# State-space mixer, cross-attention and quantised gated feed-forward layer over tokens

A Trainium2 kernel in raw Bass, and a series of changes to it. Each change is traced through the code, then its result is given.

The program runs four phases in turn, `heads`, `mixer`, `cross` and `ffn`, each with one instruction stream per engine. In `ffn`, the sync program loads six parameter arrays and then streams groups of 512 tokens into the two halves of `xin`. Vector and Scalar turn the integer weights into `w`, `wh`, `wl` and `w_d`; for each group Tensor transposes the input, forms gate and up products in PSUM for six chunks of the 704 hidden columns, and accumulates the down product in `b_o`. Scalar applies the Silu, Vector multiplies gate and up and does the layer normalisation, and Pool raises the variance to the power -0.5. Named semaphores such as `par`, `con`, `hid`, `var` and `pw` order every hand-over, with the waits inside the group loop counted from the group and chunk indices.

## The inputs

The reference program's inputs, by name, type and shape:

~~~text
x: float32 [64, 64, 256]
ctx_1024: float32 [64, 64, 128]
fside_BxSx2_0: float32 [64, 64, 2]
L0_attn_norm_w: float32 [256]
L0_attn_in_proj_w: float32 [6448, 256]
L0_attn_conv_w: float32 [3072, 4]
L0_attn_conv_b: float32 [3072]
L0_attn_dt_bias: float32 [48]
L0_attn_A_log: float32 [48]
L0_attn_D_param: float32 [48]
L0_attn_inner_norm_w: float32 [3072]
L0_attn_out_proj_w: float32 [256, 3072]
L0_attn_conv_state: float32 [1, 3072, 3]
L0_attn_ssm_state: float32 [1, 48, 128, 64]
L0_xattn_Wq: float32 [256, 256]
L0_xattn_Wkv: float32 [128, 512]
L0_xattn_Wout: float32 [256, 256]
L0_xattn_bout: float32 [256]
L0_ffn_wq_gate: int32 [704, 256]
L0_ffn_s_gate: float32 [704]
L0_ffn_wq_up: int32 [704, 256]
L0_ffn_s_up: float32 [704]
L0_ffn_wq_down: int32 [256, 704]
L0_ffn_s_down: float32 [256]
~~~

## The kernel

This version passes the check below. Parts that the changes do not touch are left out, as marked.

~~~python
import concourse.bass as bass
from concourse import mybir
from contextlib import ExitStack
F32 = mybir.dt.float32
F32R = mybir.dt.float32r
I32 = mybir.dt.int32
ALU = mybir.AluOpType
ACT = mybir.ActivationFunctionType
AX = mybir.AxisListType
P = 128
SEQS, S, D = 64, 64, 256
TOKENS = SEQS * S
KT = D // P
GT = 512
GROUPS = TOKENS // GT
TILES = GT // P
HEADS, HP, N = 48, 64, 128
INNER = HEADS * HP
PAIRS = HEADS // 2
TAPS = 4
BATCH = 6
RMS_EPS = 1e-5
LN_EPS = 1e-5
R_MOV, R_STA = 4, 16
R_ALL = R_MOV + R_STA + S
C_W, C_CB, C_IW, C_CS, C_EDGE, C_N = 0, 4, 5, 6, 9, 12
HL_STEPS = 5
ROW_DMAS = 16
LN_STEPS = 8 + 2 * TILES
AFTER_INTRA, AFTER_OUT, AFTER_SUMS = 3, (5, 8), 12
PEEL = 4
AUX = 2 * N + HEADS
def pools(nc, ctx):
    def sb(name, shape, dt=F32):
        return ctx.enter_context(nc.sbuf_tensor(name, shape, dt))
    def ps(name, shape=(P, 512)):
        return ctx.enter_context(nc.psum_tensor(name, list(shape), F32))
    def sem(name):
        return ctx.enter_context(nc.semaphore(name))
    return sb, ps, sem
def spread(ap, axis, n):
    ap = ap.unsqueeze(axis)
    shape = list(ap.shape)
    shape[axis] = n
    return ap.to_broadcast(shape)
# ... lines 46 to 61 left out
def heads(nc, tables, x, aux_w, dt_par, norm_w, chan_par, d_rows, wout, x_t, c_t, g_mat, mov_rows, sta_rows,
# ... lines 63 to 65 left out
    with ExitStack() as ctx:
# ... lines 67 to 114 left out
        def _(sp):
            for dst, src in ((ident[:], k_ident), (reset[:], k_reset), (norm_c[:], norm_w), (aux_raw[:], aux_w),
                             (dtp[:], dt_par)):
                sp.dma_start(dst, src).then_inc(s["par"], 16)
            def at(dram, g):
                return dram[bass.ds(g, 1)].squeeze(0)
            def store_rows(g, q):
                def part(hh, n):
                    return rows[hh * PAIRS:(hh + 1) * PAIRS, q, n].bitcast(F32)
# ... lines 124 to 133 left out
            def body(r, i, q, a, b, c):
# ... lines 135 to 138 left out
                if r == 0:
                    for dst, src in ((par[:, :, 0:C_EDGE], chan_par), (d_all[:], d_rows.partition_broadcast(P)),
                                     (eye2[:], k_eye2), (raw_mov[:], k_mov), (raw_sta[:], k_sta), (raw_sel[:], k_sel)):
                        sp.dma_start(dst, src).then_inc(s["tab_in"], 16)
                if r == 1:
                    sp.dma_start(tables["wo"][:], wout).then_inc(s["wo_in"], 16)
# ... lines 145 to 162 left out
        def _(pool):
            pool.memset(mhalf[:], -0.5).then_inc(s["fill"], 1)
            pool.memset(tables["ones"][:], 1.0).then_inc(s["fill"], 1)
            pool.wait_ge(s["fill"], 2)
            def body(r, i, q, a, b, c):
                if a:
                    pool.wait_ge(s["rs"], i + 1)
                    pool.tensor_tensor(rstd[:, q], rstd[:, q], mhalf[:], ALU.pow).then_inc(s["pw"], 1)
                    if r >= 2:
                        pool.wait_ge(s["p_aux"], 3 * (i - 1))
                    for kt in range(KT):
                        pool.wait_ge(s["xt"], KT * i + kt + 1)
                        pool.wait_ge(s["xh"], KT * i + kt + 1)
                        pool.tensor_tensor(xl[:, q, kt], xt[:, q, kt], xh[:, q, kt].bitcast(F32), ALU.subtract
                                           ).then_inc(s["xl"], 1)
            rounds(pool, body)
        @block.scalar
        def _(act):
            act.wait_ge(s["par"], 16 * 5)
            act.activation(aux_hi[:], aux_raw[:], ACT.Copy).then_inc(s["con_act"], 1)
            act.activation(a_neg[:], dtp[:, 1:2], ACT.Exp).then_inc(s["con_act"], 1)
            def body(r, i, q, a, b, c):
                if a:
                    act.wait_ge(s[f"in{q}"], 8 * (i - q) + 16)
                    if r >= 1:
                        act.wait_ge(s["rs"], i)
                    for t in range(TILES):
                        act.activation(squares[:, t], xa[:, q, t], ACT.Square, accum_out=ss[:, q, t:t + 1]
                                       ).then_inc(s["sq"], 1)
                if c:
                    m = i - 2
                    act.wait_ge(s["v"], m + 1)
                    if r >= 3:
                        act.wait_ge(s["dt"], 2 * m)
                    act.activation(dt[:], v[:, q], ACT.Abs).then_inc(s["sp"], 1)
                    act.wait_ge(s["sp"], 3 * m + 1)
                    act.activation(dt[:], dt[:], ACT.Exp, scale=-1.0).then_inc(s["sp"], 1)
                    act.wait_ge(s["sp"], 3 * m + 2)
                    act.activation(dt[:], dt[:], ACT.Ln, bias=1.0).then_inc(s["sp"], 1)
                if a:
                    act.wait_ge(s["t_x"], i + 1)
                    if r >= 2:
                        act.wait_ge(s["xl"], KT * (i - 1))
                        act.wait_ge(s[f"xt_out{q}"], 8 * (i - q))
                    for kt in range(KT):
                        act.activation(xt[:, q, kt], b_t[kt][:], ACT.Copy, scale=norm_c[:, kt:kt + 1]
                                       ).then_inc(s["xt"], 1)
                if c:
                    act.wait_ge(s["cum"], m + 1)
                    if r >= 3:
                        act.wait_ge(s["ec_hl"], 2 * m)
                    act.activation(ecs[:], cum[:], ACT.Exp).then_inc(s["ecs"], 1)
                if b:
                    act.wait_ge(s["p_aux"], 3 * i)
                    if r >= 2:
                        act.wait_ge(s["p_g"], i - 1)
                    act.activation(b_sb[:], b_b[:], ACT.Copy).then_inc(s["bc"], 1)
                    if r >= 3:
                        act.wait_ge(s[f"cg_out{1 - q}"], 16 * (i - 2 + q))
                    act.activation(c_sb[:, 1 - q], b_c[:], ACT.Copy).then_inc(s["bc"], 1)
            rounds(act, body)
        @block.vector
        def _(dve):
            dve.wait_ge(s["con_act"], 2)
            dve.tensor_tensor(aux_lo[:], aux_raw[:], aux_hi[:].bitcast(F32), ALU.subtract).then_inc(s["con"], 1)
            dve.tensor_scalar(a_neg[:], a_neg[:], -1.0, None, ALU.mult).then_inc(s["con"], 1)
            dve.wait_ge(s["con"], 2)
            n_tab = [0]
            def made(ins):
# ... lines 232 to 250 left out
            def body(r, i, q, a, b, c):
# ... lines 252 to 255 left out
                if a:
                    dve.wait_ge(s["pw"], i + 1)
                    if r >= 1:
                        dve.wait_ge(s["t_x"], i)
                    for t in range(TILES):
                        dve.tensor_scalar(xs[:, t], xa[:, q, t], rstd[:, q, t:t + 1], None, ALU.mult
                                          ).then_inc(s["xs"], 1)
                if c:
                    dve.wait_ge(s["sp"], 3 * (m + 1))
                    dve.scalar_tensor_tensor(dt[:], v[:, q], 0.0, dt[:], ALU.max, ALU.add).then_inc(s["dt"], 1)
                    dve.wait_ge(s["dt"], 2 * m + 1)
                    dve.tensor_scalar(dt[:], dt[:], a_neg[:], None, ALU.mult).then_inc(s["dt"], 1)
                    dve.wait_ge(s["dt"], 2 * m + 2)
                    if r >= 3:
                        dve.wait_ge(s["ecs"], m)
                    dve.tensor_tensor_scan(cum[:], reset[:], dt[:], 0.0, ALU.mult, ALU.add).then_inc(s["cum"], 1)
                if a:
                    dve.wait_ge(s["t_x"], i + 1)
                    if r >= 2:
                        dve.wait_ge(s["p_aux"], 3 * (i - 1))
# ... lines 276 to 292 left out
                if b:
                    dve.wait_ge(s["p_aux"], 3 * (i - 1) + 1)
                    if r >= 3:
                        dve.wait_ge(s["sp"], 3 * (i - 2))
                    dve.tensor_scalar(v[:, 1 - q], b_dt[0:HEADS, :], dtp[:, 0:1], None, ALU.add).then_inc(s["v"], 1)
                    dve.wait_ge(s["p_g"], i)
                    if r >= 3:
                        dve.wait_ge(s[f"cg_out{1 - q}"], 16 * (i - 2 + q))
# ... lines 301 to 308 left out
        def _(pe):
            pe.wait_ge(s["par"], 16 * 5)
            pe.wait_ge(s["con"], 2)
            def body(r, i, q, a, b, c):
                if a:
                    if r >= 1:
                        pe.wait_ge(s["xt"], KT * i)
                    for t in range(TILES):
                        pe.wait_ge(s["xs"], TILES * i + t + 1)
                        for kt in range(KT):
                            last = pe.transpose(b_t[kt][:, t * P:(t + 1) * P], xs[:, t, kt * P:(kt + 1) * P], ident[:])
                    last.then_inc(s["t_x"], 1)
                if b:
                    pe.wait_ge(s["xl"], KT * i)
                    for n, (bank, lo, size) in enumerate(((b_dt, 2 * N, HEADS), (b_b, 0, N), (b_c, N, N))):
                        if r >= 2:
                            if n == 0:
                                pe.wait_ge(s["v"], i - 1)
                            else:
                                pe.wait_ge(s["bc"], 2 * (i - 1))
                        parts = [(w[:, kt, lo:lo + size], xv[:, 1 - q, kt]) for kt in range(KT)
                                 for w, xv in ((aux_hi, xh), (aux_hi, xl), (aux_lo, xh))]
                        split_product(pe, bank[0:size, :], parts).then_inc(s["p_aux"], 1)
                    pe.wait_ge(s["bc"], 2 * i)
                    if r >= 2:
                        pe.wait_ge(s["g"], 2 * (i - 1))
                    for t in range(TILES):
                        ts = slice(t * P, (t + 1) * P)
                        last = pe.matmul(b_g[:, ts], b_sb[:, ts], c_sb[:, 1 - q, ts], start=True, stop=True)
                    last.then_inc(s["p_g"], 1)
            rounds(pe, body)
def mixer(nc, tables, x, pair_w, x1, x_t, c_t, g_mat, mov_rows, sta_rows, ec_rows):
    xg = x.rearrange("(g t p) d -> g p t d", p=P, t=TILES)
    x1g = x1.rearrange("(g t p) d -> g p t d", p=P, t=TILES)
    with ExitStack() as ctx:
# ... lines 344 to 384 left out
        def groups(eng, body):
            body(0, 0)
            with eng.Fori(1, GROUPS) as g:
                body(1, g)
        @block.sync
        def _(sp):
            def store(g):
                sp.wait_ge(s["ln_done"], TILES * (g + 1))
                sp.dma_start(x1g[bass.ds(g, 1)].squeeze(0), xo[:]).then_inc(s["out_st"], 16)
            def body(r, g):
                def of_group(dram):
                    return dram[bass.ds(g, 1)].squeeze(0)
# ... lines 397 to 407 left out
                for dst, src in ((x_raw[:], x_t), (c_raw[:], c_t), (g_raw[:], g_mat)):
                    sp.dma_start(dst, of_group(src)).then_inc(s["raw_in"], 16)
                for b in range(PAIRS // BATCH):
                    q = b % 2
# ... lines 412 to 443 left out
        def _(pool):
            pool.memset(mb[:], 0.0).then_inc(s["fill"], 1)
            pool.memset(mhalf[:], -0.5).then_inc(s["fill"], 1)
            pool.wait_ge(s["fill"], 2)
            def sumsq(g, k, q, last=False):
                pool.wait_ge(s["act_sq"], g * PAIRS + k + 1)
# ... lines 450 to 568 left out
        def _(dve):
# ... lines 570 to 584 left out
            def normalise(g):
                dve.wait_ge(s["sum_pe"], g + 1)
                dve.wait_ge(s["x_in"], 16 * (g + 1))
                la = 0
                def step(ins):
                    nonlocal la
                    la += 1
                    ins.then_inc(s["ln_a"], 1)
                def upto():
                    dve.wait_ge(s["ln_a"], LN_STEPS * g + la)
                step(dve.tensor_scalar(ry[:], b_y[:, 0:TILES], 1.0 / INNER, RMS_EPS, ALU.mult, ALU.add))
                upto()
                step(dve.tensor_scalar(r1[:], xa[:], 2.0, None, ALU.mult))
                upto()
                dve.wait_ge(s["pool_pow"], 2 * g + 1)
                for t in range(TILES):
                    step(dve.scalar_tensor_tensor(r1[:, t], b_out[t // 2][:, (t % 2) * D:(t % 2) * D + D],
                                                  ry[:, t:t + 1], r1[:, t], ALU.mult, ALU.add))
                upto()
                for t in range(TILES):
                    step(dve.bn_stats(st6[:, t], r1[:, t]))
                upto()
                step(dve.tensor_tensor(mv[:, :, 0], st6[:, :, 1], st6[:, :, 4], ALU.add))
                step(dve.tensor_tensor(mv[:, :, 1], st6[:, :, 1], st6[:, :, 4], ALU.subtract))
                step(dve.tensor_tensor(mv[:, :, 2], st6[:, :, 2], st6[:, :, 5], ALU.add))
                upto()
                step(dve.tensor_scalar(mv[:, :, 0], mv[:, :, 0], 0.5, None, ALU.mult))
                step(dve.tensor_tensor(mv[:, :, 1], mv[:, :, 1], mv[:, :, 1], ALU.mult))
                step(dve.tensor_scalar(mv[:, :, 2], mv[:, :, 2], 1.0 / D, LN_EPS, ALU.mult, ALU.add))
                upto()
                dve.scalar_tensor_tensor(rl[:], mv[:, :, 1], 0.25, mv[:, :, 2], ALU.mult, ALU.add
                                         ).then_inc(s["var_done"], 1)
                dve.wait_ge(s["pool_pow"], 2 * g + 2)
                for t in range(TILES):
                    dve.tensor_scalar(xo[:, t], r1[:, t], mv[:, t, 0:1], rl[:, t:t + 1], ALU.subtract,
                                      ALU.mult).then_inc(s["ln_done"], 1)
                assert la == LN_STEPS
            def body(r_g, g):
# ... lines 623 to 630 left out
                for i, (raw, hi, lo) in enumerate(((x_raw, xh, xl), (c_raw, ch, cl))):
                    dve.tensor_copy(hi[:], raw[:]).then_inc(s["hl"], 1)
                    dve.wait_ge(s["hl"], HL_STEPS * g + 2 * (i + 1))
                    dve.tensor_tensor(lo[:], raw[:], hi[:].bitcast(F32), ALU.subtract).then_inc(s["hl"], 1)
                def weights_lo(k, q):
                    dve.wait_ge(s["w_hi"], g * PAIRS + k + 1)
# ... lines 637 to 697 left out
        def _(pe):
# ... lines 699 to 701 left out
            xparts = [(xh[:, kt], xl[:, kt]) for kt in range(KT)]
            pe.wait_ge(s["fill"], 2)
            def intra(g, k, q):
                n = g * PAIRS + k
# ... lines 706 to 802 left out
X_HEADS, XD, CTX = 32, 8, 128
CT = D // P
NT = TOKENS // P
DVE_PT = 3
LN_T = 6
# ... lines 808 to 810 left out
ROUND = 12582912.0
def cross(nc, x1, ctx_in, pos, wq, wkv, wout, bout, x2, k_ident, k_freq, k_heads, k_ones4):
    x1t = x1.rearrange("(t p) d -> t p d", p=P)
    ctt = ctx_in.rearrange("(t p) d -> t p d", p=P)
    x2t = x2.rearrange("(t p) d -> t p d", p=P)
    with ExitStack() as ctx:
# ... lines 817 to 868 left out
        def _(sp):
            for dst, src in ((ident[:], k_ident), (freq[:], k_freq), (heads4[:], k_heads), (ones4[:], k_ones4),
                             (wq_s[:], wq.rearrange("(k p) n -> p k n", p=P)), (wkv_s[:], wkv),
                             (wo_s[:], wout.rearrange("(k p) n -> p k n", p=P)),
                             (bo_s[:], bout.partition_broadcast(P)),
                             (pos_s[:], pos.rearrange("(t p) a -> p t a", p=P))):
                sp.dma_start(dst, src).then_inc(s["par"], 16)
            def store(m, q):
                sp.wait_ge(s["xo"], m + 1)
                sp.dma_start(x2t[bass.ds(m, 1)].squeeze(0), xo[:, q]).then_inc(s[f"out{q}"], 16)
            def body(r, i, q, a, b, c):
                if a:
                    if r >= 2:
                        sp.wait_ge(s["t_x"], i - 1)
                        sp.wait_ge(s["xb"], i - 1)
                    sp.dma_start(xin[:, q], x1t[bass.ds(i, 1)].squeeze(0)).then_inc(s[f"in{q}"], 16)
                    sp.dma_start(cin[:, q], ctt[bass.ds(i, 1)].squeeze(0)).then_inc(s[f"in{q}"], 16)
                if r >= 3:
                    store(i - 3, 1 - q)
            rounds(sp, body)
            store(NT - 1, 1)
            for q in range(2):
                sp.wait_ge(s[f"out{q}"], 16 * (NT // 2))
        @block.gpsimd
        def _(pool):
            pool.memset(v4[:], 0.0).then_inc(s["fill"], 1)
            pool.memset(mhalf[:], -0.5).then_inc(s["fill"], 1)
            pool.wait_ge(s["fill"], 2)
            pool.wait_ge(s["par"], 16 * 9)
            def body(r, i, q, a, b, c):
                if a:
                    pool.wait_ge(s["ropet"], i + 1)
                    pool.wait_ge(s["ropeu"], 2 * (i + 1))
                    if r >= 2:
                        pool.wait_ge(s["p_t"], i - 1)
                    pool.tensor_tensor(rqk[:, q], rt[:, q].rearrange("p h a b -> p (h a b)"),
                                       ru[:, q].rearrange("p h a b -> p (h a b)"), ALU.add).then_inc(s["rope2"], 1)
                if c:
                    pool.wait_ge(s["var"], i - 1)
                    pool.tensor_tensor(rl[:], rl[:], mhalf[:], ALU.pow).then_inc(s["pw"], 1)
                if a:
                    pool.wait_ge(s[f"in{q}"], 16 * (i - q) + 32)
                    if r >= 2:
                        pool.wait_ge(s["ln"], LN_T * (i - 2) + 1)
                    pool.tensor_tensor(xb[:, q], xin[:, q], bo_s[:], ALU.add).then_inc(s["xb"], 1)
            rounds(pool, body)
        @block.scalar
        def _(act):
            act.wait_ge(s["trig_dve"], TRIG_STEPS)
            act.activation(trig[:, 1], ang[:], ACT.Sin).then_inc(s["trig_act"], 1)
            act.activation(trig[:, 0], red[:], ACT.Sin).then_inc(s["trig_act"], 1)
            def body(r, i, q, a, b, c):
                if a:
                    act.wait_ge(s["t_x"], i + 1)
                    if r >= 2:
                        act.wait_ge(s["p_v"], i - 1)
                    act.activation(xT[:, q], b_tx[:, 0:3 * P], ACT.Copy).then_inc(s["act_x"], 1)
                    act.activation(cdup[:, q], spread(b_tx[:, 2 * P:3 * P].rearrange("p (b k) -> p b k", b=2), 2, 2),
                                   ACT.Copy).then_inc(s["act_cd"], 1)
                if b:
                    n = i - 1
                    for r4 in range(4):
                        act.wait_ge(s["sub"], 4 * n + r4 + 1)
                        act.activation(pr[:, r4], pr[:, r4], ACT.Exp, scale=XD ** -0.5).then_inc(s["ex"], 1)
                if a:
                    act.wait_ge(s["p_v"], i + 1)
                    if r >= 2:
                        act.wait_ge(s["p_pv"], i - 1)
                    for seq in range(2):
                        for hp in range(2):
                            h = slice(hp * S, hp * S + S)
                            act.activation(v4[h, q, seq, :, :, hp * XD:(hp + 1) * XD],
                                           b_v[h, seq * D:(seq + 1) * D].rearrange(
                                               "p (g r h d) -> p g r h d", g=8, r=2, h=2)[:, :, :, hp],
                                           ACT.Copy).then_inc(s["v4"], 1)
                if b:
                    for r4 in range(DVE_PT):
                        act.wait_ge(s["p_pt"], 4 * n + r4 + 1)
                        if r4 == 0 and r >= 2:
                            act.wait_ge(s["p_pv"], n)
                        act.activation(pT[:, r4], b_s[r4][:].rearrange("p (n t) -> p n t", t=P),
                                       ACT.Copy).then_inc(s["pt_act"], 1)
                if a:
                    act.wait_ge(s["kbd"], i + 1)
                    if r >= 2:
                        act.wait_ge(s["p_s"], 4 * (i - 1))
                    act.activation(qT[:, q], b_t[:, 0:CT * P].rearrange("p (c t) -> p c t", c=CT),
                                   ACT.Copy).then_inc(s["act_q"], 1)
            rounds(act, body)
        @block.vector
        def _(dve):
            n_trig = [0]
            def trig_step(ins):
                ins.then_inc(s["trig_dve"], 1)
                n_trig[0] += 1
                dve.wait_ge(s["trig_dve"], n_trig[0])
            dve.wait_ge(s["par"], 16 * 9)
            trig_step(dve.tensor_tensor(ang[:].rearrange("p t (a f) -> p (t a) f", f=2),
                                        spread(pos_s[:].rearrange("p t a -> p (t a)"), 2, 2),
# ... lines 968 to 974 left out
            dve.wait_ge(s["trig_act"], 2)
            dve.tensor_scalar(trig[:, 2], trig[:, 1], -1.0, None, ALU.mult).then_inc(s["trig_dve"], 1)
            dve.wait_ge(s["trig_dve"], n_trig[0] + 1)
            assert n_trig[0] == TRIG_STEPS
# ... lines 979 to 989 left out
            def keys(r, i, q):
# ... lines 991 to 993 left out
                dve.tensor_tensor(kbd[:, q], spread(b_t[:, CT * P:2 * CT * P].rearrange("p (c k) -> p c k", k=S), 2, 4),
                                  spread(heads4[:], 1, 2 * CT), ALU.mult).then_inc(s["kbd"], 1)
            def maxima(r, n):
                def subtract(r4):
# ... lines 998 to 1000 left out
                    dve.tensor_tensor(pr[:, r4], b_s[r4][:].rearrange("p (h k) -> p h k", k=S),
                                      spread(mx[:, r4], 2, S), ALU.subtract).then_inc(s["sub"], 1)
                for r4 in range(4):
                    dve.wait_ge(s["p_s"], 4 * n + r4 + 1)
# ... lines 1005 to 1015 left out
            def normalise(n):
                dve.wait_ge(s["p_pv"], n + 1)
                dve.reciprocal(rec[:], b_v[:, CT * P:2 * CT * P]).then_inc(s["rec"], 1)
                dve.wait_ge(s["rec"], n + 1)
                dve.tensor_tensor(aT[:], b_v[:, 0:CT * P], rec[:], ALU.mult).then_inc(s["at"], 1)
            def finish(r, m, q):
                dve.wait_ge(s["p_out"], m + 1)
                dve.tensor_tensor(r1[:], b_tx[:, 0:D], xb[:, q], ALU.add).then_inc(s["ln"], 1)
                layernorm_tile(dve, s, m, r1, st6, mv, rl)
                dve.wait_ge(s["pw"], m + 1)
                if r >= 4:
                    dve.wait_ge(s[f"out{q}"], 8 * (m - q))
                dve.tensor_scalar(xo[:, q], r1[:], mv[:, 0:1], rl[:], ALU.subtract, ALU.mult).then_inc(s["xo"], 1)
            def body(r, i, q, a, b, c):
                if c:
# ... lines 1031 to 1043 left out
        def _(pe):
            pe.wait_ge(s["par"], 16 * 9)
            pe.wait_ge(s["fill"], 2)
            def transpose_in(r, i, q):
                pe.wait_ge(s[f"in{q}"], 16 * (i - q) + 32)
                if r >= 3:
                    pe.wait_ge(s["ln"], LN_T * (i - 3) + 1)
                for c in range(CT):
                    pe.transpose(b_tx[:, c * P:(c + 1) * P], xin[:, q, c * P:(c + 1) * P], ident[:])
                pe.transpose(b_tx[:, 2 * P:3 * P], cin[:, q], ident[:]).then_inc(s["t_x"], 1)
            def scores(r, n, q):
                pe.wait_ge(s["act_q"], n + 1)
# ... lines 1056 to 1069 left out
            def project(r, i, q):
                pe.wait_ge(s["act_x"], i + 1)
                if r >= 1:
                    pe.wait_ge(s["ropeu"], 2 * i)
# ... lines 1074 to 1087 left out
            def out_proj(m, a):
# ... lines 1089 to 1091 left out
                else:
                    pe.wait_ge(s["ln"], LN_T * (m - 1) + 1)
                for c in range(CT):
                    last = pe.matmul(b_tx[:, 0:D], aT[:, c * P:(c + 1) * P], wo_s[:, c], start=c == 0, stop=c == CT - 1)
# ... lines 1096 to 1103 left out
            def transpose_qk(r, i, q):
# ... lines 1105 to 1108 left out
                for c in range(2 * CT):
                    last = pe.transpose(b_t[:, c * P:(c + 1) * P], rqk[:, q, c * P:(c + 1) * P], ident[:])
                last.then_inc(s["p_t"], 1)
            def attend(n, q, a):
# ... lines 1113 to 1141 left out
TRIG_STEPS = 10
def layernorm_tile(dve, s, i, r1, st6, mv, rl):
    n = LN_T * i
    dve.wait_ge(s["ln"], n + 1)
    dve.bn_stats(st6[:], r1[:]).then_inc(s["ln"], 1)
    dve.wait_ge(s["ln"], n + 2)
    dve.tensor_tensor(mv[:, 0:2], st6[:, 1:3], st6[:, 4:6], ALU.add).then_inc(s["ln"], 1)
    dve.tensor_tensor(mv[:, 2:3], st6[:, 1:2], st6[:, 4:5], ALU.subtract).then_inc(s["ln"], 1)
    dve.wait_ge(s["ln"], n + 4)
    dve.tensor_scalar(mv[:, 0:1], mv[:, 0:1], 0.5, None, ALU.mult).then_inc(s["ln"], 1)
    dve.tensor_tensor(mv[:, 2:3], mv[:, 2:3], mv[:, 2:3], ALU.mult).then_inc(s["ln"], 1)
    dve.wait_ge(s["ln"], n + 6)
    dve.tensor_scalar(rl[:], mv[:, 1:2], 1.0 / D, LN_EPS, ALU.mult, ALU.add).then_inc(s["lnb"], 1)
    dve.wait_ge(s["lnb"], i + 1)
    dve.scalar_tensor_tensor(rl[:], mv[:, 2:3], 0.25, rl[:], ALU.mult, ALU.add).then_inc(s["var"], 1)
HID = 704
HC = (HID + P - 1) // P
AHEAD = 2
def ffn(nc, x2, wg, wu, wd, sc, sdown, out, k_ident):
    x2g = x2.rearrange("(g t p) d -> g p t d", p=P, t=TILES)
    og = out.rearrange("(g t p) d -> g p t d", p=P, t=TILES)
    with ExitStack() as ctx:
        sb, ps, sem = pools(nc, ctx)
        ident = sb("f_ident", [P, P])
        raw = sb("f_raw", [P, KT, 2, HID], I32)
        w = sb("f_w", [P, KT, 2, HID])
        wh = sb("f_wh", [P, KT, 2, HID], F32R)
        wl = sb("f_wl", [P, KT, 2, HID], F32R)
        raw_d = sb("f_rawdown", [P, HC, D], I32)
        w_d = sb("f_wdown", [P, HC, D])
        scl = sb("f_scl", [P, 2, HC])
        sd = sb("f_sdown", [P, D])
        mhalf = sb("f_mhalf", [P, TILES])
        xin = sb("f_xin", [P, 2, TILES, D])
        xh = sb("f_xh", [P, 2, KT, GT], F32R)
        xl = sb("f_xl", [P, 2, KT, GT], F32R)
        sg = sb("f_sg", [P, 2, GT])
        hid = sb("f_hid", [P, 2, GT])
        r1 = sb("f_r1", [P, TILES, D])
        st6 = sb("f_st6", [P, TILES, 6])
        mv = sb("f_mv", [P, TILES, 3])
        rl = sb("f_rl", [P, TILES])
        xo = sb("f_xo", [P, TILES, D])
        b_t = [ps(f"f_bank_t{i}") for i in range(2)]
        b_g = [ps(f"f_bank_g{i}") for i in range(2)]
        b_u = [ps(f"f_bank_u{i}") for i in range(2)]
        b_o = [ps(f"f_bank_o{i}") for i in range(2)]
        names = "par fill con wh in0 in1 t_x act_x dve_x p_g p_u sg hid p_o ln var pw xo out".split()
        s = {n: sem("f_" + n) for n in names}
        block = ctx.enter_context(nc.Block())
        LN_G = 8 + TILES
        sizes = [min(P, HID - c * P) for c in range(HC)]
        def groups(eng, body):
            body(0, 0, 0, True)
            body(1, 1, 1, True)
            with eng.Fori(1, GROUPS // 2 - 1) as j:
                for q in range(2):
                    body(2, 2 * j + q, q, True)
            body(2, GROUPS - 2, 0, True)
            body(2, GROUPS - 1, 1, False)
        @block.sync
        def _(sp):
            for dst, src in ((ident[:], k_ident), (raw[:, :, 0], wg), (raw[:, :, 1], wu), (raw_d[:], wd),
                             (scl[:], sc), (sd[:], sdown.partition_broadcast(P))):
                sp.dma_start(dst, src).then_inc(s["par"], 16)
            def store(g):
                sp.wait_ge(s["xo"], TILES * (g + 1))
                sp.dma_start(og[bass.ds(g, 1)].squeeze(0), xo[:]).then_inc(s["out"], 16)
            def body(r, g, q, ahead):
                if r >= 2:
                    sp.wait_ge(s["ln"], LN_G * (g - 2) + 2)
                sp.dma_start(xin[:, q], x2g[bass.ds(g, 1)].squeeze(0)).then_inc(s[f"in{q}"], 16)
                if r >= 2:
                    store(g - 2)
            groups(sp, body)
            store(GROUPS - 2)
            store(GROUPS - 1)
            sp.wait_ge(s["out"], 16 * GROUPS)
        @block.gpsimd
        def _(pool):
            pool.memset(mhalf[:], -0.5).then_inc(s["fill"], 1)
            pool.wait_ge(s["fill"], 1)
            pool.wait_ge(s["par"], 16 * 6)
            with pool.Fori(0, GROUPS) as g:
                pool.wait_ge(s["var"], g + 1)
                pool.tensor_tensor(rl[:], rl[:], mhalf[:], ALU.pow).then_inc(s["pw"], 1)
        @block.scalar
        def _(act):
            act.wait_ge(s["par"], 16 * 6)
            act.wait_ge(s["con"], 1)
            act.activation(wh[:], w[:], ACT.Copy).then_inc(s["wh"], 1)
            def round_x(g, q):
                act.wait_ge(s["t_x"], g + 1)
                for kt in range(KT):
                    act.activation(xh[:, q, kt], b_t[kt][:], ACT.Copy).then_inc(s["act_x"], 1)
            def body(r, g, q, ahead):
                for c, n in enumerate(sizes):
                    act.wait_ge(s["p_g"], g * HC + c + 1)
                    if r >= 1 or c >= 2:
                        act.wait_ge(s["hid"], g * HC + c - 1)
                    act.activation(sg[0:n, c % 2], b_g[c % 2][0:n, :], ACT.Silu,
                                   scale=scl[0:n, 0, c:c + 1]).then_inc(s["sg"], 1)
                    if ahead and c == AHEAD:
                        round_x(g + 1, 1 - q)
            round_x(0, 0)
            groups(act, body)
        @block.vector
        def _(dve):
            dve.wait_ge(s["par"], 16 * 6)
            dve.tensor_scalar(w[:], raw[:], -128.0, None, ALU.add).then_inc(s["con"], 1)
            dve.tensor_scalar(w_d[:], raw_d[:], -128.0, None, ALU.add).then_inc(s["con"], 1)
            dve.wait_ge(s["con"], 2)
            dve.tensor_tensor(w_d[:], w_d[:], spread(sd[:], 1, HC), ALU.mult).then_inc(s["con"], 1)
            dve.wait_ge(s["wh"], 1)
            dve.tensor_tensor(wl[:], w[:], wh[:].bitcast(F32), ALU.subtract).then_inc(s["con"], 1)
            def rest_x(g, q):
                for kt in range(KT):
                    dve.wait_ge(s["act_x"], KT * g + kt + 1)
                    dve.tensor_tensor(xl[:, q, kt], b_t[kt][:], xh[:, q, kt].bitcast(F32), ALU.subtract
                                      ).then_inc(s["dve_x"], 1)
            def normalise(r, g):
                dve.wait_ge(s["pw"], g + 1)
                if r >= 1:
                    dve.wait_ge(s["out"], 16 * g)
                for t in range(TILES):
                    dve.tensor_scalar(xo[:, t], r1[:, t], mv[:, t, 0:1], rl[:, t:t + 1], ALU.subtract,
                                      ALU.mult).then_inc(s["xo"], 1)
            def body(r, g, q, ahead):
                for c, n in enumerate(sizes):
                    dve.wait_ge(s["p_u"], g * HC + c + 1)
                    dve.wait_ge(s["sg"], g * HC + c + 1)
                    if r >= 1 or c >= 2:
                        dve.wait_ge(s["p_o"], g * HC + c - 1)
                    dve.scalar_tensor_tensor(hid[0:n, c % 2], b_u[c % 2][0:n, :], scl[0:n, 1, c:c + 1],
                                             sg[0:n, c % 2], ALU.mult, ALU.mult).then_inc(s["hid"], 1)
                    if c == 0 and r >= 1:
                        normalise(r - 1, g - 1)
                    if ahead and c == AHEAD:
                        rest_x(g + 1, 1 - q)
                la = 0
                def step(ins):
                    nonlocal la
                    la += 1
                    ins.then_inc(s["ln"], 1)
                def upto():
                    dve.wait_ge(s["ln"], LN_G * g + la)
                dve.wait_ge(s["p_o"], g * HC + HC)
                for half in range(2):
                    h = slice(2 * half, 2 * half + 2)
                    step(dve.tensor_tensor(r1[:, h], b_o[half][:].rearrange("p (t d) -> p t d", d=D),
                                           xin[:, q, h], ALU.add))
                upto()
                for t in range(TILES):
                    step(dve.bn_stats(st6[:, t], r1[:, t]))
                upto()
                step(dve.tensor_tensor(mv[:, :, 0], st6[:, :, 1], st6[:, :, 4], ALU.add))
                step(dve.tensor_tensor(mv[:, :, 1], st6[:, :, 1], st6[:, :, 4], ALU.subtract))
                step(dve.tensor_tensor(mv[:, :, 2], st6[:, :, 2], st6[:, :, 5], ALU.add))
                upto()
                step(dve.tensor_scalar(mv[:, :, 0], mv[:, :, 0], 0.5, None, ALU.mult))
                step(dve.tensor_tensor(mv[:, :, 1], mv[:, :, 1], mv[:, :, 1], ALU.mult))
                step(dve.tensor_scalar(mv[:, :, 2], mv[:, :, 2], 1.0 / D, LN_EPS, ALU.mult, ALU.add))
                upto()
                dve.scalar_tensor_tensor(rl[:], mv[:, :, 1], 0.25, mv[:, :, 2], ALU.mult, ALU.add
                                         ).then_inc(s["var"], 1)
                assert la == LN_G
            rest_x(0, 0)
            groups(dve, body)
            normalise(2, GROUPS - 1)
        @block.tensor
        def _(pe):
            pe.wait_ge(s["par"], 16 * 6)
            pe.wait_ge(s["con"], 4)
            def transpose_x(r, g, q):
                pe.wait_ge(s[f"in{q}"], 8 * (g - q) + 16)
                if r >= 1:
                    pe.wait_ge(s["act_x"], KT * g)
                    pe.wait_ge(s["dve_x"], KT * g)
                for t in range(TILES):
                    for kt in range(KT):
                        last = pe.transpose(b_t[kt][:, t * P:(t + 1) * P], xin[:, q, t, kt * P:(kt + 1) * P], ident[:])
                last.then_inc(s["t_x"], 1)
            def gate_up(r, g, q, c, n):
                if r >= 1 or c >= 2:
                    pe.wait_ge(s["sg"], g * HC + c - 1)
                    pe.wait_ge(s["hid"], g * HC + c - 1)
                for u, bank, name in ((0, b_g, "p_g"), (1, b_u, "p_u")):
                    parts = [(a[:, kt, u, c * P:c * P + n], b[:, q, kt]) for kt in range(KT)
                             for a, b in ((wh, xh), (wh, xl), (wl, xh))]
                    for i, (a, b) in enumerate(parts):
                        last = pe.matmul(bank[c % 2][0:n, :], a, b, start=i == 0, stop=i == len(parts) - 1)
                    last.then_inc(s[name], 1)
            def down(r, g, c, n):
                pe.wait_ge(s["hid"], g * HC + c + 1)
                if c == 0 and r >= 1:
                    pe.wait_ge(s["ln"], LN_G * (g - 1) + 2)
                for t in range(TILES):
                    last = pe.matmul(b_o[t // 2][:, (t % 2) * D:(t % 2) * D + D],
                                     hid[0:n, c % 2, t * P:(t + 1) * P], w_d[0:n, c],
                                     start=c == 0 and t % 2 == 0, stop=c == HC - 1, skip_group_check=True)
                last.then_inc(s["p_o"], 1)
            def body(r, g, q, ahead):
                pe.wait_ge(s["act_x"], KT * (g + 1))
                pe.wait_ge(s["dve_x"], KT * (g + 1))
                for c, n in enumerate(sizes):
                    gate_up(r, g, q, c, n)
                    if c >= 1:
                        down(r, g, c - 1, sizes[c - 1])
                    if ahead and c == AHEAD:
                        transpose_x(r + 1, g + 1, 1 - q)
                down(r, g, HC - 1, sizes[HC - 1])
            transpose_x(0, 0, 0)
            groups(pe, body)
_SCRATCH = {"x_t": (GROUPS, P, KT, GT), "c_t": (GROUPS, P, GT), "g_mat": (GROUPS, P, TILES, S),
            "mov_rows": (GROUPS, PAIRS, 2, 2, TILES, 2, S), "sta_rows": (GROUPS, PAIRS, 2, TILES, 2, P),
            "ec_rows": (GROUPS, PAIRS, 2, 2, GT), "x1": (TOKENS, D), "x2": (TOKENS, D)}
def constants(np):
    r, col = np.arange(R_ALL)[:, None], np.arange(GT)[None]
    mask_row = r - R_MOV - R_STA
    mov = np.where(((r - R_MOV) % 8 == col // S) & (r >= R_MOV) & (mask_row < 0), -1.0, 0.0)
    mov = np.where((mask_row >= 0) & (mask_row > col % S), -1e30, mov)
    p = np.arange(P)[None]
    sta = np.where((r < R_MOV) & (r % 2 == p // S), 1.0, 0.0)
    sta = np.where((mask_row >= 0) & (mask_row == p % S), 1.0, sta)
    pc = np.arange(P)[:, None]
    own = (np.arange(P)[None] % S) // XD == pc // S
    consts = {
        "k_ident": np.eye(P), "k_eye2": np.tile(np.eye(S), (2, 1)),
        "k_reset": np.tile((np.arange(GT) % S != 0) * 1.0, (HEADS, 1)),
        "k_mov": mov, "k_sta": sta,
        "k_sel": (np.arange(4)[:, None] % 2 == p // HP) * 1.0,
        "k_freq": np.tile([[1.0, 10000.0 ** -0.5]], (P, 1)),
        "k_heads": np.repeat((pc % 32 // XD == np.arange(4)[None]) * 1.0, S, axis=1).reshape(P, 4, S),
        "k_ones4": own * 1.0,
    }
    return {k: np.ascontiguousarray(v, np.float32) for k, v in consts.items()}
def arrange(np, i):
    w = i["L0_attn_in_proj_w"]
    wz, wx = w[:INNER], w[INNER:2 * INNER]
    wb, wc, wd = np.split(w[2 * INNER:], [N, 2 * N])
    order = np.concatenate([np.arange(0, HEADS, 2), np.arange(1, HEADS, 2)])
    def pair_major(m):
        return m.reshape(PAIRS, P, KT, P).transpose(0, 3, 2, 1).reshape(PAIRS, P, KT * P)
    def padded(m):
        return np.concatenate([m, np.zeros((HC * P - HID,) + m.shape[1:], m.dtype)])
    h0 = i["L0_attn_ssm_state"][0].reshape(PAIRS, 2, N, HP).transpose(0, 2, 1, 3).reshape(PAIRS, N, P)
    chan = np.concatenate([i["L0_attn_conv_w"], i["L0_attn_conv_b"][:, None], i["L0_attn_inner_norm_w"][:, None],
                           i["L0_attn_conv_state"][0]], axis=1)
    out = {
        "x": i["x"].reshape(TOKENS, D),
        "pair_w": np.concatenate([pair_major(wx), pair_major(wz), h0], axis=2),
        "aux_w": np.concatenate([wb, wc, wd[order]]).T.reshape(KT, P, AUX).transpose(1, 0, 2),
        "dt_par": np.stack([i["L0_attn_dt_bias"][order], i["L0_attn_A_log"][order]], axis=1),
        "chan_par": chan.reshape(PAIRS, P, C_EDGE).transpose(1, 0, 2),
# ... lines 1396 to 1402 left out
        "f_wu": i["L0_ffn_wq_up"].T.reshape(KT, P, HID).transpose(1, 0, 2),
        "f_wd": padded(i["L0_ffn_wq_down"].T).reshape(HC, P, D).transpose(1, 0, 2),
        "f_sc": np.stack([padded(i["L0_ffn_s_gate"]), padded(i["L0_ffn_s_up"])]).reshape(2, HC, P).transpose(2, 0, 1),
        "f_sd": i["L0_ffn_s_down"],
    }
    return {k: np.ascontiguousarray(v) for k, v in out.items()}
def program(nc, d, out):
    with ExitStack() as ctx:
        tables = resident(nc, ctx)
        heads(nc, tables, d["x"], d["aux_w"], d["dt_par"], d["norm_w"], d["chan_par"], d["d_rows"], d["wout"],
              d["x_t"], d["c_t"], d["g_mat"], d["mov_rows"], d["sta_rows"], d["ec_rows"],
              d["k_ident"], d["k_reset"], d["k_eye2"], d["k_mov"], d["k_sta"], d["k_sel"])
        mixer(nc, tables, d["x"], d["pair_w"], d["x1"], d["x_t"], d["c_t"], d["g_mat"],
              d["mov_rows"], d["sta_rows"], d["ec_rows"])
    cross(nc, d["x1"], d["ctx"], d["pos"], d["x_wq"], d["x_wkv"], d["x_wout"], d["x_bout"], d["x2"],
          d["k_ident"], d["k_freq"], d["k_heads"], d["k_ones4"])
    ffn(nc, d["x2"], d["f_wg"], d["f_wu"], d["f_wd"], d["f_sc"], d["f_sd"], out, d["k_ident"])
def kernel(**inputs):
# ... lines 1421 to 1425 left out
    d = {k: nc.dram_tensor(k, v.shape, mybir.dt.from_np(v.dtype), kind="ExternalInput").ap() for k, v in arrays.items()}
    d.update({k: nc.dram_tensor(k, shape, F32).ap() for k, shape in _SCRATCH.items()})
    out = nc.dram_tensor("out", (TOKENS, D), F32, kind="ExternalOutput").ap()
# ... lines 1429 to 1432 left out
~~~

## The check

Each version is built for the chip and then run in the instruction-level simulator with its race detector on. The run must end, and the outputs must be finite and agree with the reference within bounds. A version can fail by a data race (a PSUM bank conflict among them), a semaphore race, a deadlock, NaN or inf, wrong values, a read of memory that it has not written, or a refusal by the build. The simulator fills memory that was never written with NaN and refuses most reads of bytes that still belong to an earlier tile.

## Change 1, to the kernel above

~~~diff
--- before.py
+++ after.py
@@ -1221,7 +1221,6 @@
         def _(pool):
             pool.memset(mhalf[:], -0.5).then_inc(s["fill"], 1)
             pool.wait_ge(s["fill"], 1)
-            pool.wait_ge(s["par"], 16 * 6)
             with pool.Fori(0, GROUPS) as g:
                 pool.wait_ge(s["var"], g + 1)
                 pool.tensor_tensor(rl[:], rl[:], mhalf[:], ALU.pow).then_inc(s["pw"], 1)
~~~

The change removes the wait on `par` from the Pool program of `ffn`, so that after its `fill` wait it goes directly into the loop over groups. Two things are to be checked: whether the `pow` on `rl` and `mhalf` is ordered after every write of its inputs by `var` and `fill` alone, and whether no Pool instruction in `ffn` touches a buffer that the six `par` loads fill.

The only compute instruction in Pool's loop is `pool.tensor_tensor(rl[:], rl[:], mhalf[:], ALU.pow)`. Its operand `mhalf` is written by Pool's own `memset`, which raises `fill` to 1, and `pool.wait_ge(s["fill"], 1)` still stands before the loop. Its operand `rl` is written by Vector's closing `scalar_tensor_tensor` of each group, which adds 1 to `var`. Trip `g` waits for `g + 1`, so it starts after the write of group `g`. Vector writes `rl` for the next group only after `normalise` for `g`, which waits for `pw` at `g + 1`, so that write cannot overtake the `pow`. The first place holds.

The six loads fill `ident`, the two halves of `raw`, `raw_d`, `scl` and `sd`. Pool's program names none of them. Their readers are on Scalar, Vector and Tensor, and each of those programs still opens with `wait_ge(s["par"], 16 * 6)`. The removed line carried no increment, so every other count is unchanged.

Verdict: it passes the check.

Result: the version passed the check.

## Change 2, to the kernel above

~~~diff
--- before.py
+++ after.py
@@ -1227,7 +1227,6 @@
                 pool.tensor_tensor(rl[:], rl[:], mhalf[:], ALU.pow).then_inc(s["pw"], 1)
         @block.scalar
         def _(act):
-            act.wait_ge(s["par"], 16 * 6)
             act.wait_ge(s["con"], 1)
             act.activation(wh[:], w[:], ACT.Copy).then_inc(s["wh"], 1)
             def round_x(g, q):
~~~

The change removes the Scalar program's opening wait on `par` in `ffn`, leaving the wait for `con` at 1 as its first. Two things are to be checked: whether `con` can reach 1 only after all six `par` loads, that of `scl` included, have landed, and whether `w` is completely written when `con` reaches 1 and `wh` is made from it.

Every increment of `con` is on a Vector instruction, and Vector's program opens with `dve.wait_ge(s["par"], 16 * 6)`. Six loads add 16 each to `par`, so 96 needs every increment of all six. The first increment of `con` comes after that wait, and Scalar's `act.wait_ge(s["con"], 1)` comes after that increment. Scalar's reads of `scl` in the Silu activations stand later in the same program. They therefore follow the landing of `scl`, through Vector.

The first instruction on `con` is the `tensor_scalar` that writes the whole of `w[:]` from `raw[:]`; the second writes `w_d`. The Trainium skill's page "PSUM — Partial Sum Buffer" says that Vector's queue is a strict FIFO and that an increment attached to an engine instruction fires on completion, so the count of 1 belongs to `w`, and the passing kernel already has this same wait. The increment sits on that instruction and fires at its completion. `act.activation(wh[:], w[:], ACT.Copy)` therefore reads a finished `w`. Nothing waits on an event that the removed line produced, so no engine is held up.

Verdict: it passes the check.

Result: the version passed the check.

## Change 3, on top of change 2

~~~diff
--- before.py
+++ after.py
@@ -1186,7 +1186,7 @@
         b_g = [ps(f"f_bank_g{i}") for i in range(2)]
         b_u = [ps(f"f_bank_u{i}") for i in range(2)]
         b_o = [ps(f"f_bank_o{i}") for i in range(2)]
-        names = "par fill con wh in0 in1 t_x act_x dve_x p_g p_u sg hid p_o ln var pw xo out".split()
+        names = "par_gu par fill con wh in0 in1 t_x act_x dve_x p_g p_u sg hid p_o ln var pw xo out".split()
         s = {n: sem("f_" + n) for n in names}
         block = ctx.enter_context(nc.Block())
         LN_G = 8 + TILES
@@ -1201,8 +1201,9 @@
             body(2, GROUPS - 1, 1, False)
         @block.sync
         def _(sp):
-            for dst, src in ((ident[:], k_ident), (raw[:, :, 0], wg), (raw[:, :, 1], wu), (raw_d[:], wd),
-                             (scl[:], sc), (sd[:], sdown.partition_broadcast(P))):
+            for dst, src in ((raw[:, :, 0], wg), (raw[:, :, 1], wu), (ident[:], k_ident)):
+                sp.dma_start(dst, src).then_inc(s["par_gu"], 16)
+            for dst, src in ((scl[:], sc), (raw_d[:], wd), (sd[:], sdown.partition_broadcast(P))):
                 sp.dma_start(dst, src).then_inc(s["par"], 16)
             def store(g):
                 sp.wait_ge(s["xo"], TILES * (g + 1))
@@ -1221,7 +1222,6 @@
         def _(pool):
             pool.memset(mhalf[:], -0.5).then_inc(s["fill"], 1)
             pool.wait_ge(s["fill"], 1)
-            pool.wait_ge(s["par"], 16 * 6)
             with pool.Fori(0, GROUPS) as g:
                 pool.wait_ge(s["var"], g + 1)
                 pool.tensor_tensor(rl[:], rl[:], mhalf[:], ALU.pow).then_inc(s["pw"], 1)
@@ -1243,14 +1243,12 @@
                     if ahead and c == AHEAD:
                         round_x(g + 1, 1 - q)
             round_x(0, 0)
+            act.wait_ge(s["par"], 16 * 3)
             groups(act, body)
         @block.vector
         def _(dve):
-            dve.wait_ge(s["par"], 16 * 6)
+            dve.wait_ge(s["par_gu"], 16 * 3)
             dve.tensor_scalar(w[:], raw[:], -128.0, None, ALU.add).then_inc(s["con"], 1)
-            dve.tensor_scalar(w_d[:], raw_d[:], -128.0, None, ALU.add).then_inc(s["con"], 1)
-            dve.wait_ge(s["con"], 2)
-            dve.tensor_tensor(w_d[:], w_d[:], spread(sd[:], 1, HC), ALU.mult).then_inc(s["con"], 1)
             dve.wait_ge(s["wh"], 1)
             dve.tensor_tensor(wl[:], w[:], wh[:].bitcast(F32), ALU.subtract).then_inc(s["con"], 1)
             def rest_x(g, q):
@@ -1305,12 +1303,15 @@
                                          ).then_inc(s["var"], 1)
                 assert la == LN_G
             rest_x(0, 0)
+            dve.wait_ge(s["par"], 16 * 3)
+            dve.tensor_scalar(w_d[:], raw_d[:], -128.0, None, ALU.add).then_inc(s["con"], 1)
+            dve.wait_ge(s["con"], 3)
+            dve.tensor_tensor(w_d[:], w_d[:], spread(sd[:], 1, HC), ALU.mult).then_inc(s["con"], 1)
             groups(dve, body)
             normalise(2, GROUPS - 1)
         @block.tensor
         def _(pe):
-            pe.wait_ge(s["par"], 16 * 6)
-            pe.wait_ge(s["con"], 4)
+            pe.wait_ge(s["par_gu"], 16 * 3)
             def transpose_x(r, g, q):
                 pe.wait_ge(s[f"in{q}"], 8 * (g - q) + 16)
                 if r >= 1:
@@ -1321,6 +1322,8 @@
                         last = pe.transpose(b_t[kt][:, t * P:(t + 1) * P], xin[:, q, t, kt * P:(kt + 1) * P], ident[:])
                 last.then_inc(s["t_x"], 1)
             def gate_up(r, g, q, c, n):
+                if r == 0 and c == 0:
+                    pe.wait_ge(s["con"], 2)
                 if r >= 1 or c >= 2:
                     pe.wait_ge(s["sg"], g * HC + c - 1)
                     pe.wait_ge(s["hid"], g * HC + c - 1)
@@ -1332,6 +1335,8 @@
                     last.then_inc(s[name], 1)
             def down(r, g, c, n):
                 pe.wait_ge(s["hid"], g * HC + c + 1)
+                if c == 0 and r == 0:
+                    pe.wait_ge(s["con"], 4)
                 if c == 0 and r >= 1:
                     pe.wait_ge(s["ln"], LN_G * (g - 1) + 2)
                 for t in range(TILES):
~~~

The change splits the parameter loads of `ffn` between `par_gu` and `par`, drops Pool's `par` wait, moves the `w_d` preparation behind `rest_x(0, 0)`, and places Tensor's `con` waits inside `gate_up` and `down`. Two things are to be checked: whether `con` at 2, 3 and 4 still marks the writes its waiters need, and whether every reader of `scl` waits for `par` at 48.

Vector now raises `con` in the order `w`, `wl`, first pass on `w_d`, multiplication by `sd`. The write of `wl` waits for `wh` at 1, which Scalar raises after `con` at 1, so 2 covers `w`, `wh` and `wl`. Tensor waits for 2 before its first gate product. Only three increments precede `dve.wait_ge(s["con"], 3)`, so 3 means that `raw_d` minus 128 is in `w_d`. The fourth is the multiplication, and Tensor waits for 4 before the first `down`. Vector reaches 4 needing `par_gu` and `par` at 48 and Scalar's `wh` at 1 and `act_x` at 2, none of which depends on Tensor's gate, up or down products, so no circle forms.

`scl`, `raw_d` and `sd` are the three loads on `par`, so 48 needs all of them. Scalar reads `scl` inside `groups`, behind `act.wait_ge(s["par"], 16 * 3)`; Vector reads it inside `groups`, behind its own such wait. The loads of `raw` and `ident` bring `par_gu` to 48 for Vector and Tensor. Pool touches only `mhalf` and `rl`, ordered by `fill` and `var`.

Verdict: it passes the check.

Result: the version passed the check.

## Change 4, on top of change 3

~~~diff
--- before.py
+++ after.py
@@ -1222,6 +1222,7 @@
         def _(pool):
             pool.memset(mhalf[:], -0.5).then_inc(s["fill"], 1)
             pool.wait_ge(s["fill"], 1)
+            pool.wait_ge(s["par"], 16 * 6)
             with pool.Fori(0, GROUPS) as g:
                 pool.wait_ge(s["var"], g + 1)
                 pool.tensor_tensor(rl[:], rl[:], mhalf[:], ALU.pow).then_inc(s["pw"], 1)
~~~

The change puts a wait for `par` at `16 * 6` into the Pool program of `ffn`, between its `fill` wait and its loop over groups. Two things are to be checked: whether the loads that increment `par` bring it to 96, and whether Pool enters its loop and raises `pw` for the `normalise` calls that wait on it.

In the version it starts from, `par` is incremented by three loads, those of `scl`, `raw_d` and `sd`, 16 each. The other three raise `par_gu`. So `par` ends at 48, and the added `pool.wait_ge(s["par"], 16 * 6)` asks for 96. Pool passes its `fill` wait and stops there, before its loop.

The `pow` that raises `pw` is inside that loop, so `pw` stays at 0. Group 0 runs, since nothing in it waits for `pw`. In group 1 Vector finishes chunk 0, bringing `hid` to 7, and enters `normalise` for group 0, which waits for `pw` at 1. Vector stops.

Tensor issues the gate and up products of chunk 2 and stops in `down` for chunk 1, which needs `hid` at 8. The transposes for group 2 stand behind that, so Scalar stops in `round_x` at `t_x` at 3. Sync stops in `store` of group 0 at `xo` at 4, which `normalise` would have raised. All five programs are parked.

Verdict: it deadlocks.

Result: the version deadlocked.

~~~text
DeadlockException: Deadlock detected!
simulate(): machine quiescent with 27 timeline(s) still parked — deadlock:
  The program has branches, so an instruction said to be still to come may never run.
  Core 0: PL is stuck at I-5652 (RegisterMove, just before kernel.py
~~~

## Change 5, on top of change 3

~~~diff
--- before.py
+++ after.py
@@ -1322,8 +1322,6 @@
                         last = pe.transpose(b_t[kt][:, t * P:(t + 1) * P], xin[:, q, t, kt * P:(kt + 1) * P], ident[:])
                 last.then_inc(s["t_x"], 1)
             def gate_up(r, g, q, c, n):
-                if r == 0 and c == 0:
-                    pe.wait_ge(s["con"], 2)
                 if r >= 1 or c >= 2:
                     pe.wait_ge(s["sg"], g * HC + c - 1)
                     pe.wait_ge(s["hid"], g * HC + c - 1)
@@ -1335,8 +1333,6 @@
                     last.then_inc(s[name], 1)
             def down(r, g, c, n):
                 pe.wait_ge(s["hid"], g * HC + c + 1)
-                if c == 0 and r == 0:
-                    pe.wait_ge(s["con"], 4)
                 if c == 0 and r >= 1:
                     pe.wait_ge(s["ln"], LN_G * (g - 1) + 2)
                 for t in range(TILES):
~~~

The change removes the two first-group waits on `con` from the Tensor program, at 2 in `gate_up` and at 4 in `down`. Two things are to be checked: whether the `act_x` and `dve_x` waits in `body` order the first reads of `wh` and `wl` after their writes, and whether the `hid` wait in `down` orders the first read of `w_d` after its multiplication by `sd`.

Before the first `gate_up`, Tensor's `body` waits for `act_x` and `dve_x` at 2. Both increments of `dve_x` come from the subtractions in `rest_x(0, 0)`, which stand behind the write of `wl` in Vector's program. That write stands behind `dve.wait_ge(s["wh"], 1)`, which Scalar raises when `wh` is complete. The Trainium skill's page "PSUM — Partial Sum Buffer" says that Vector's queue is a strict FIFO and that an increment attached to an engine instruction fires on completion, so a finished second subtraction means a finished `wl`. The count of 2 on `dve_x` thus covers `wh` and `wl`.

The first `down` waits for `hid` at 1. That increment comes from Vector's `scalar_tensor_tensor` for chunk 0 of group 0, inside `groups`. The multiplication of `w_d` by `sd` stands before `groups`, itself behind `dve.wait_ge(s["con"], 3)`. By the same order of Vector's queue, `hid` at 1 comes after the finished multiplication, so Tensor reads a complete `w_d`. The waits left on `con`, 1 on Scalar and 3 on Vector, are met by Vector's four increments.

Verdict: it passes the check.

Result: the version passed the check.
